# A change to a kernel

A Trainium2 kernel in raw Bass. Each change is traced through the code before it is run; then its result is given, and at the end why.

## The inputs

From the reference program:

~~~python
kernel_name = 'mk_gnn_ffn_d1_gnn_r8_cb85c2'
~~~

The reference program's inputs, by name, type and shape:

~~~text
x: float32 [384, 1024]
src: int32 [6144]
dst: int32 [6144]
edge_type_5: int32 [6144]
L0_gnn_edge_type_weights: float32 [4]
L0_gnn_wq: float32 [1024, 1024]
L0_gnn_bq: float32 [1024]
L0_gnn_wk: float32 [1024, 1024]
L0_gnn_bk: float32 [1024]
L0_gnn_wv: float32 [1024, 1024]
L0_gnn_bv: float32 [1024]
L0_gnn_wiq: float32 [1024, 1024]
L0_gnn_biq: float32 [1024]
L0_gnn_wik: float32 [1024, 1024]
L0_gnn_bik: float32 [1024]
L0_gnn_wiv: float32 [1024, 1024]
L0_gnn_biv: float32 [1024]
L0_gnn_wo: float32 [1024, 1024]
L0_gnn_bo: float32 [1024]
L0_ffn_q_w: float32 [1024, 1024]
L0_ffn_k_w: float32 [1024, 1024]
L0_ffn_v_w: float32 [64, 1024, 128]
L0_ffn_o_w: float32 [64, 128, 1024]
L0_ffn_sel_v_w: float32 [64, 1024]
L0_ffn_sel_o_w: float32 [64, 1024]
L0_ffn_route_scale: float32 [1]
~~~

## The kernel

This version passes the check below. Parts that the changes do not touch are left out, as marked.

~~~python
import concourse.bass as bass
from concourse import mybir
from contextlib import ExitStack
P = 128
N = 384
NT = N // P
D = 1024
KT = D // P
HALF = D // 2
EDGES = 6144
CHUNKS = EDGES // P
GD = 64
PAIRS = D // P
FH = 8
FE = 8
GROUPS = 2 * FH
EPS = 1e-5
GNN_SCALE = 1.0 / 8.0
FFN_SCALE = float(P) ** -0.5
NO_EDGE = -(2.0 ** 120)
RING = 3
U_PAIR = 3 * PAIRS
U_WO = U_PAIR + 3 * PAIRS
U_ROUTER = U_WO + 8
U_HEAD = U_ROUTER + 1
HEAD_UNITS = 12
BODY_UNITS = 18
U_LOOP = U_HEAD + HEAD_UNITS
U_LAST = U_LOOP + (FH - 1) * BODY_UNITS - 2
UNITS = U_LAST + 8
assert UNITS % RING == 0 and U_ROUTER % RING == 2 and BODY_UNITS % RING == 0
LN_BANKS = (6, 7, 3, 4, 5, 0)
WO_BANKS = ((3, 4, 5), (0, 1, 2))
LN_STEPS = 2 * NT
RF = 2
GF = 7
QF, KF = 5, 0
VF = ((2, 3, 4), (0, 1, 2))
SF = (5, 6, 7)
TF = (0, 1, 2)
TF_FIRST = (3, 4, 6)
OF = ((3, 4, 5), (6, 7, 3))
OF_LAST = ((0, 1, 2), (5, 6, 7))
CF = 4
PIECE = CHUNKS // PAIRS
class Tally:
    def __init__(self, sem):
        self.sem, self.n, self.turns = sem, 0, 0
    def add(self, instruction):
        instruction.then_inc(self.sem, 1)
        self.n += 1
    def value(self):
        return self.turns + self.n
    def enter(self, turn, per_turn):
        self.start, self.per_turn = self.n, per_turn
        self.turns = turn * per_turn
    def leave(self, turns):
        assert self.n - self.start == self.per_turn, (self.n - self.start, self.per_turn)
        self.n, self.turns = self.start + self.per_turn * turns, 0
def gnn_switch_kernel(nc, x_in, units, biases, bo, edge_type_weights, route_scale, edge_cols, src_row, dst_row, out):
    fp32, f32r, bf16 = mybir.dt.float32, mybir.dt.float32r, mybir.dt.bfloat16
    fp16, int32 = mybir.dt.float16, mybir.dt.int32
    ALU, ACT, AX = mybir.AluOpType, mybir.ActivationFunctionType, mybir.AxisListType.X
    ctx = ExitStack()
    with ctx:
        def sb(name, shape, dt):
            return ctx.enter_context(nc.sbuf_tensor(name, shape, dt))
        def sem(name):
            return ctx.enter_context(nc.semaphore(name))
# ... lines 70 to 96 left out
        S = scratch[:, 0:6 * N].rearrange("p (t n) -> p t n", t=6)
# ... lines 98 to 101 left out
        F = scratch[:, 3072:3072 + NT * N].rearrange("p (t n) -> p t n", t=NT)
# ... lines 103 to 131 left out
        neg_mx = sb("neg_mx", [P, 6], fp32)
        row_sum = sb("row_sum", [P, 6], fp32)
        inv_sum = sb("inv_sum", [P, 6], fp32)
        holds = sb("holds", [P, 6], fp32)
        best = sb("best", [P, 6, 3 * GROUPS], fp32)
        v_gate = sb("v_gate", [P, NT, FE], fp32)
        bank = [ctx.enter_context(nc.psum_tensor(f"bank{i}", [P, 512], fp32)) for i in range(8)]
        gate_rows_dram = nc.dram_tensor("gate_rows_scratch", (FH * FE, N), fp32).ap()
        raw_landed = [sem(f"raw_landed{s}") for s in range(RING)]
        hi_ready, unit_used = sem("hi_ready"), sem("unit_used")
        lo_ready = [sem(f"lo_ready{s}") for s in range(RING)]
        x0_landed = sem("x0_landed")
        x_landed = [sem(f"x_landed{t}") for t in range(NT)]
        consts_landed, bo_landed = sem("consts_landed"), sem("bo_landed")
        pool_consts, pool_step, dve_consts = sem("pool_consts"), sem("pool_step"), sem("dve_consts")
        var_ready, rstd_ready, normed_ready = sem("var_ready"), sem("rstd_ready"), sem("normed_ready")
        normed_T, hT_hi_done, hT_lo_done = sem("normed_T"), sem("hT_hi_done"), sem("hT_lo_done")
        tile_done, act_warm, last_normed = sem("tile_done"), sem("act_warm"), sem("last_normed")
        qkv_hi_done, qkv_lo_done = sem("qkv_hi_done"), sem("qkv_lo_done")
        rows_landed, keys_made = sem("rows_landed"), sem("keys_made")
        hot_ready, hot_used, counts_done = sem("hot_ready"), sem("hot_used"), sem("counts_done")
        etw_abs_ready, etw_exp, etw_exp1, etw_log = (sem("etw_abs_ready"), sem("etw_exp"), sem("etw_exp1"),
                                                     sem("etw_log"))
        picks_ready, picks_added = sem("picks_ready"), sem("picks_added")
        v2_cleared, mask_ready, dve_step = sem("v2_cleared"), sem("mask_ready"), sem("dve_step")
        q2_hi_done, q2_lo_done, k2_hi_done, k2_lo_done = (sem("q2_hi_done"), sem("q2_lo_done"), sem("k2_hi_done"),
                                                          sem("k2_lo_done"))
        v2T_ready, v2_back, v2_hi_done, v2_lo_done = (sem("v2T_ready"), sem("v2_back"), sem("v2_hi_done"),
                                                      sem("v2_lo_done"))
        scores_done, max_ready, exp_done, norm_done = (sem("scores_done"), sem("max_ready"), sem("exp_done"),
                                                       sem("norm_done"))
        probs_T, pT_hi_done, pT_lo_done = sem("probs_T"), sem("pT_hi_done"), sem("pT_lo_done")
        pair_out = sem("pair_out")
        oT_hi_done, oT_lo_done, bo_added = sem("oT_hi_done"), sem("oT_lo_done"), sem("bo_added")
        router_exp, gates_ready, gates_T, gateT_ready = (sem("router_exp"), sem("gates_ready"), sem("gates_T"),
                                                         sem("gateT_ready"))
        gates_stored, rows_ready = sem("gates_stored"), sem("rows_ready")
        fq_hi_done, fq_lo_done, fk_hi_done, fk_lo_done = (sem("fq_hi_done"), sem("fq_lo_done"), sem("fk_hi_done"),
                                                          sem("fk_lo_done"))
        v_gated, fv_hi_done, fv_lo_done = sem("v_gated"), sem("fv_hi_done"), sem("fv_lo_done")
        f_scores, f_max, f_exp, f_norm = sem("f_scores"), sem("f_max"), sem("f_exp"), sem("f_norm")
        f_probs_T, f_pT_hi, f_pT_lo = sem("f_probs_T"), sem("f_pT_hi"), sem("f_pT_lo")
        f_context, context_ready = sem("f_context"), sem("context_ready")
        gated_ready, gc_hi_done, gc_lo_done, out_added = (sem("gated_ready"), sem("gc_hi_done"), sem("gc_lo_done"),
                                                          sem("out_added"))
        out_stored = sem("out_stored")
        bo_row = mask8[:].rearrange("p t n -> p (t n)")[:, 0:D]
        x_tiles = x_in.rearrange("(t p) d -> p t d", p=P)
        out_tiles = out.rearrange("(t p) d -> p t d", p=P)
        block = ctx.enter_context(nc.Block())
        @block.sync
        def _(sp):
            def load_x(t):
                sp.dma_start(x[:, t, :], x_tiles[:, t, :]).then_inc(x_landed[t], 16)
            def load_first(s):
                sp.dma_start(w_raw[:, s, :], units[s]).then_inc(raw_landed[s], 16)
            for f in range(2):
                cols = slice(f * HALF, (f + 1) * HALF)
                sp.dma_start(x[:, 0, cols], x_tiles[:, 0, cols]).then_inc((x0_landed, x_landed[0])[f], 16)
            load_x(1)
            load_x(2)
            load_first(0)
            load_first(1)
            sp.dma_start(rows[:, 0, :], src_row[0].partition_broadcast(P)).then_inc(rows_landed, 16)
            sp.dma_start(rows[:, 1, :], dst_row[0].partition_broadcast(P)).then_inc(rows_landed, 16)
            load_first(2)
            sp.dma_start(bo_row, bo.partition_broadcast(P)).then_inc(bo_landed, 16)
            with sp.Fori(1, UNITS // RING) as turn:
                for s in range(RING):
                    sp.wait_ge(lo_ready[s], turn)
                    sp.dma_start(w_raw[:, s, :], units[turn * RING + s]).then_inc(raw_landed[s], 16)
            for f in range(2):
                for t in range(NT):
                    sp.wait_ge(out_added, 6 * FH + NT * f + t + 1)
                    sp.dma_start(out_tiles[:, t, f * HALF:(f + 1) * HALF],
                                 x[:, t, f * HALF:(f + 1) * HALF]).then_inc(out_stored, 16)
            sp.wait_ge(out_stored, 16 * 2 * NT)
        @block.gpsimd
        def _(pool):
            pool.memset(minus_half[:], -0.5).then_inc(pool_consts, 1)
            pool.memset(ident[:], 0.0).then_inc(pool_step, 1)
            pool.wait_ge(pool_step, 1)
            pool.affine_select(out=ident[:], in_=ident[:], compare_op=ALU.not_equal, fill=1.0, base=0,
                               pattern=[[-1, P]], channel_multiplier=1).then_inc(pool_consts, 1)
            def rstds_of(turn):
                for t in range(NT):
                    n = turn * NT + t + 1
                    pool.wait_ge(var_ready, n)
                    pool.tensor_tensor(rstd[:, t:t + 1], var_eps[:, t:t + 1], minus_half[:],
                                       ALU.pow).then_inc(pool_step, 1)
                    pool.wait_ge(pool_step, 4 + n)
                    pool.tensor_tensor(shift[:, t:t + 1], neg_mean[:, t:t + 1], rstd[:, t:t + 1],
                                       ALU.mult).then_inc(rstd_ready, 1)
            def make_lo(u, s):
                pool.wait_ge(hi_ready, u + 1)
                pool.tensor_tensor(w_lo[:, s, :], w_raw[:, s, :], w_hi[:, s, :].bitcast(fp32),
                                   ALU.subtract).then_inc(lo_ready[s], 1)
            pool.memset(later[:], 1.0).then_inc(pool_step, 1)
            pool.wait_ge(pool_step, 2)
            pool.affine_select(out=later[:], in_=later[:], compare_op=ALU.is_gt, fill=0.0, base=0,
                               pattern=[[1, P]], channel_multiplier=-1).then_inc(pool_consts, 1)
            pool.iota(iota_i, pattern=[[1, N]], base=0, channel_multiplier=0).then_inc(pool_consts, 1)
            pool.iota(chunk_base[:], pattern=[[4, CHUNKS]], base=32, channel_multiplier=0).then_inc(pool_consts, 1)
            for e in range(FE):
                pool.memset(desc[:, e:e + 1], float(FE - e)).then_inc(pool_consts, 1)
            pool.memset(eye_wide, 0.0).then_inc(pool_step, 1)
            pool.memset(eye_self[:], 0.0).then_inc(pool_step, 1)
            pool.wait_ge(pool_step, 4)
            pool.affine_select(out=eye_wide, in_=eye_wide, compare_op=ALU.not_equal, fill=1.0, base=2 * P,
                               pattern=[[-1, 5 * P]], channel_multiplier=1).then_inc(pool_consts, 1)
            pool.affine_select(out=eye_self[:], in_=eye_self[:], compare_op=ALU.not_equal, fill=2.0 ** (30 - 127),
                               base=0, pattern=[[-1, P]], channel_multiplier=1).then_inc(pool_consts, 1)
            pool.wait_ge(pool_consts, 1)
            rstds_of(0)
            with pool.Fori(0, U_PAIR // RING + 1) as turn:
                for s in (0, 2):
                    make_lo(turn * RING + s, s)
            pool.memset(v2_hi[:].bitcast(fp32), 0.0).then_inc(v2_cleared, 1)
            pool.memset(v2_lo[:].bitcast(fp32), 0.0).then_inc(v2_cleared, 1)
            pool.wait_ge(picks_ready, 2)
            pool.tensor_tensor(picked_3, picked_3, picked_2, ALU.add).then_inc(picks_added, 1)
            with pool.Fori(U_PAIR // RING + 1, U_HEAD // RING) as turn:
                for s in range(RING):
                    make_lo(turn * RING + s, s)
            rstds_of(1)
            with pool.Fori(U_HEAD // RING, UNITS // RING) as turn:
                for s in range(RING):
                    make_lo(turn * RING + s, s)
        @block.scalar
        def _(act):
            act.wait_ge(pool_consts, 1)
            act.activation(warm[:], minus_half[:], ACT.Exp).then_inc(act_warm, 1)
            for dst, src in ((bias[:], biases), (edge[:], edge_cols),
                             (etw[:], edge_type_weights.partition_broadcast(P)),
                             (rs[:], route_scale.partition_broadcast(P))):
                act.dma_start(dst, src).then_inc(consts_landed, 16)
            def hi_at(base, step, per):
                first, turn = base
                u = first + step
                s = u % RING
                landed = 16 * (u // RING + 1)
                act.wait_ge(raw_landed[s], turn * (16 * per // RING) + landed)
                act.wait_ge(unit_used, turn * per + (u - (RING - 1)))
                act.activation(w_hi[:, s, :], w_raw[:, s, :], ACT.Copy).then_inc(hi_ready, 1)
            def hi_fixed(u, fresh=False):
                s = u % RING
                act.wait_ge(raw_landed[s], 16 * (u // RING + 1))
                if not fresh:
                    act.wait_ge(unit_used, u - (RING - 1))
                act.activation(w_hi[:, s, :], w_raw[:, s, :], ACT.Copy).then_inc(hi_ready, 1)
            def normalise(turn, t):
                act.wait_ge(rstd_ready, turn * NT + t + 1)
                act.activation(normed[:, t, :], x[:, t, :], ACT.Identity, scale=rstd[:, t:t + 1],
                               bias=shift[:, t:t + 1]).then_inc(normed_ready, 1)
            def hT_his(turn, t):
                for f in range(2):
                    n = 2 * t + f
                    act.wait_ge(normed_T, turn * LN_STEPS + n + 1)
                    act.activation(hT_hi[:, 4 * f:4 * f + 4, t * P:(t + 1) * P],
                                   bank[LN_BANKS[n]][:].rearrange("p (k n) -> p k n", k=4),
                                   ACT.Copy).then_inc(hT_hi_done, 1)
            def load_rows(piece_words):
                act.dma_start(rows[:, 0, :], src_row[piece_words].partition_broadcast(P)).then_inc(rows_landed, 16)
                act.dma_start(rows[:, 1, :], dst_row[piece_words].partition_broadcast(P)).then_inc(rows_landed, 16)
            normalise(0, 0)
            normalise(0, 1)
            hi_fixed(0, fresh=True)
            hT_his(0, 0)
            hT_his(0, 1)
            hT_his(0, 2)
            hi_fixed(1, fresh=True)
            hi_fixed(2, fresh=True)
            act.wait_ge(etw_abs_ready, 1)
            act.activation(w8[:], etw_abs[:], ACT.Exp, scale=-1.0).then_inc(etw_exp, 1)
            act.wait_ge(etw_exp1, 1)
            act.activation(etw_abs[:], w8[:], ACT.Ln).then_inc(etw_log, 1)
            with act.Fori(0, PAIRS) as j:
                for i, dst in enumerate((qT_hi, kT_hi, vT_hi)):
                    act.wait_ge(unit_used, j * 3 + i + 1)
                    act.activation(dst[:, j, :], bank[i][:, 0:N], ACT.Identity,
                                   bias=bias[:, i, bass.ds(j, 1)]).then_inc(qkv_hi_done, 1)
                    hi_at((0, j), i + 3, 3)
                act.wait_ge(keys_made, j + 1)
                load_rows(j + 1)
            def q2_hi_of(turn, b):
                act.wait_ge(unit_used, U_PAIR + 1 + turn * 3)
                act.activation(q2_hi[:], bank[6][:, 0:N], ACT.Identity, bias=b).then_inc(q2_hi_done, 1)
            def k2_hi_of(turn, b, at=6):
                act.wait_ge(unit_used, U_PAIR + 2 + turn * 3)
                act.activation(k2_hi[:], bank[at][:, 0:N], ACT.Identity, bias=b).then_inc(k2_hi_done, 1)
            def v2_hi_of(pair):
                act.wait_ge(v2_back, pair + 1)
                act.activation(v2_hi.rearrange("p t (a d) -> p t a d", a=2)[:, :, :, 0:GD],
                               bank[7][:, 0:N].rearrange("p (t a d) -> p t a d", t=NT, a=2),
                               ACT.Copy).then_inc(v2_hi_done, 1)
            def pT_hi_of(pair, head, group=None):
                banks = NT * (head if group is None else group)
                for m in range(NT):
                    act.wait_ge(probs_T, pair * 6 + NT * head + m + 1)
                    act.activation(pT_hi[:, head, m, :], bank[banks + m][:, 0:N], ACT.Copy).then_inc(pT_hi_done, 1)
            def exp_of(pair, head):
                act.wait_ge(max_ready, pair * 2 + head + 1)
                for t in range(NT):
                    c = NT * head + t
                    act.activation(S[:, c, :], S[:, c, :], ACT.Exp, bias=neg_mx[:, c:c + 1],
                                   accum_out=row_sum[:, c:c + 1]).then_inc(exp_done, 1)
            def oT_hi_of(pair, at):
                act.wait_ge(pair_out, pair + 1)
                act.activation(oT_hi[:, at, :], bank[7][:, 0:N], ACT.Copy).then_inc(oT_hi_done, 1)
            q2_hi_of(0, bias[:, 3, 0:1])
            hi_fixed(U_PAIR + 3)
            k2_hi_of(0, bias[:, 4, 0:1], 0)
            hi_fixed(U_PAIR + 4)
            exp_of(0, 0)
            exp_of(0, 1)
            with act.Fori(1, PAIRS) as j:
                hi_at((U_PAIR, j), 2, 3)
                q2_hi_of(j, bias[:, 3, bass.ds(j, 1)])
                v2_hi_of(j - 1)
                pT_hi_of(j - 1, 0)
                hi_at((U_PAIR, j), 3, 3)
                pT_hi_of(j - 1, 1)
                k2_hi_of(j, bias[:, 4, bass.ds(j, 1)])
                hi_at((U_PAIR, j), 4, 3)
                oT_hi_of(j - 1, j - 1)
                exp_of(j, 0)
                exp_of(j, 1)
            hi_fixed(U_WO + 2)
            pT_hi_of(PAIRS - 1, 0)
            v2_hi_of(PAIRS - 1)
            hi_fixed(U_WO + 3)
            pT_hi_of(PAIRS - 1, 1, 0)
            hi_fixed(U_WO + 4)
            oT_hi_of(PAIRS - 1, PAIRS - 1)
            for u in range(U_WO + 5, U_ROUTER + 2):
                hi_fixed(u)
            normalise(1, 0)
            normalise(1, 1)
            hT_his(1, 0)
            normalise(1, 2)
            hT_his(1, 1)
            hT_his(1, 2)
            hi_fixed(U_ROUTER + 2)
            act.wait_ge(unit_used, U_ROUTER + 1)
            act.activation(route[:, 0].rearrange("p g e -> p (g e)"), bank[RF][:, 0:N], ACT.Exp,
                           scale=-1.0).then_inc(router_exp, 1)
            def f_hi_of(dst, b, done, need):
                act.wait_ge(unit_used, need)
                act.activation(dst[:], bank[b][:, 0:N], ACT.Copy).then_inc(done, 1)
            def f_exp_of(head):
                for t in range(NT):
                    act.wait_ge(f_max, head * NT + t + 1)
                    act.activation(F[:, t, :], bank[SF[t]][:, 0:N], ACT.Exp, bias=neg_mx[:, t:t + 1],
                                   scale=FFN_SCALE, accum_out=row_sum[:, t:t + 1]).then_inc(f_exp, 1)
            def fv_hi_of(head):
                act.wait_ge(v_gated, head * 6 + 6)
                act.activation(v2_hi[:, :, 0:P], v_sum, ACT.Copy).then_inc(fv_hi_done, 1)
            def f_pT_hi_of(head, banks=TF):
                for m in range(NT):
                    act.wait_ge(f_probs_T, head * NT + m + 1)
                    act.activation(pT_hi[:, 0, m, :], bank[banks[m]][:, 0:N], ACT.Copy).then_inc(f_pT_hi, 1)
            def context_of(head):
                act.wait_ge(f_context, head + 1)
                act.activation(context, bank[CF][:, 0:N], ACT.Copy).then_inc(context_ready, 1)
            def gc_hi_of(head, e):
                act.wait_ge(gated_ready, head * FE + e + 1)
                act.activation(gc_hi[:, e, :], gated[:, e % 2, :], ACT.Copy).then_inc(gc_hi_done, 1)
            def load_gate_rows(head):
                act.dma_start(gate_rows,
                              gate_rows_dram[bass.ds(head * FE, FE), :].partition_broadcast(P)).then_inc(rows_ready, 16)
            hi_fixed(U_HEAD + 2)
            hi_fixed(U_HEAD + 3)
            f_hi_of(q2_hi, QF, fq_hi_done, U_HEAD + 1)
            hi_fixed(U_HEAD + 4)
            f_hi_of(k2_hi, KF, fk_hi_done, U_HEAD + 2)
            hi_fixed(U_HEAD + 5)
            hi_fixed(U_HEAD + 6)
            hi_fixed(U_HEAD + 7)
            act.wait_ge(gateT_ready, 1)
            act.dma_start(gate_rows_dram, gateT).then_inc(gates_stored, 16)
            hi_fixed(U_HEAD + 8)
            f_exp_of(0)
            hi_fixed(U_HEAD + 9)
            act.wait_ge(gates_stored, 16)
            load_gate_rows(0)
            hi_fixed(U_HEAD + 10)
            hi_fixed(U_HEAD + 11)
            hi_fixed(U_HEAD + 12)
            f_pT_hi_of(0, TF_FIRST)
            fv_hi_of(0)
            hi_fixed(U_HEAD + 13)
            f_hi_of(q2_hi, QF, fq_hi_done, U_HEAD + 11)
            f_hi_of(k2_hi, KF, fk_hi_done, U_HEAD + 12)
            def switch_head(h, last=False):
                base = (U_LOOP - BODY_UNITS, h)
                def his(first, end):
                    for i in range(first, end):
                        hi_at(base, i, BODY_UNITS)
                his(2, 3)
                context_of(h - 1)
                for e in range(4):
                    gc_hi_of(h - 1, e)
                his(3, 4)
                gc_hi_of(h - 1, 4)
                gc_hi_of(h - 1, 5)
                his(4, 5)
                gc_hi_of(h - 1, 6)
                gc_hi_of(h - 1, 7)
                load_gate_rows(h)
                his(5, 7)
                f_exp_of(h)
                his(7, 11)
                fv_hi_of(h)
                his(11, 15)
                f_pT_hi_of(h)
                if not last:
                    his(15, 20)
                    f_hi_of(q2_hi, QF, fq_hi_done, h * BODY_UNITS + (U_LOOP - BODY_UNITS + 17))
                    f_hi_of(k2_hi, KF, fk_hi_done, h * BODY_UNITS + (U_LOOP - BODY_UNITS + 18))
            with act.Fori(1, FH - 1) as h:
                switch_head(h)
            switch_head(FH - 1, last=True)
# ... lines 454 to 464 left out
            gc_hi_of(FH - 1, 7)
            for u in range(U_LAST + 4, UNITS):
                hi_fixed(u)
        @block.vector
        def _(dve):
            step = Tally(dve_step)
            def settled():
                dve.wait_ge(step.sem, step.value())
            def layer_stats(t, f):
                step.add(dve.bn_stats(stats[:, t, f, :], x[:, t, f * HALF:(f + 1) * HALF]))
            def layer_moments(t):
                settled()
                step.add(dve.bn_aggr(moments[:, t, :], stats[:, t].rearrange("p f s -> p (f s)")))
                settled()
                step.add(dve.tensor_scalar(neg_mean[:, t:t + 1], moments[:, t, 0:1], -1.0, None, ALU.mult))
                dve.tensor_scalar(var_eps[:, t:t + 1], moments[:, t, 1:2], EPS, None, ALU.add).then_inc(var_ready, 1)
            def hT_los(turn, t):
                for f in range(2):
                    n = 2 * t + f
                    dve.wait_ge(hT_hi_done, turn * LN_STEPS + n + 1)
                    to = (slice(None), slice(4 * f, 4 * f + 4), slice(t * P, (t + 1) * P))
                    dve.tensor_tensor(hT_lo[to], bank[LN_BANKS[n]][:].rearrange("p (k n) -> p k n", k=4),
                                      hT_hi[to].bitcast(fp32), ALU.subtract).then_inc(hT_lo_done, 1)
# ... lines 488 to 499 left out
            for t in range(NT):
                hT_los(0, t)
            def make_lo(turn):
                dve.wait_ge(hi_ready, turn * RING + 2)
                dve.tensor_tensor(w_lo[:, 1, :], w_raw[:, 1, :], w_hi[:, 1, :].bitcast(fp32),
                                  ALU.subtract).then_inc(lo_ready[1], 1)
            make_lo(0)
            dve.wait_ge(pool_consts, 15)
            step.add(dve.tensor_copy(iota[:], iota_i))
# ... lines 509 to 526 left out
            def qkv_lo_of(j, i, dst, hi):
                dve.wait_ge(qkv_hi_done, j * 3 + i + 1)
                dve.scalar_tensor_tensor(dst[:, j, :], bank[i][:, 0:N], bias[:, i, bass.ds(j, 1)],
                                         hi[:, j, :].bitcast(fp32), ALU.add, ALU.subtract).then_inc(qkv_lo_done, 1)
            settled()
            with dve.Fori(0, PAIRS) as j:
                step.enter(j, 5)
                dve.wait_ge(rows_landed, j * 32 + 32)
# ... lines 535 to 554 left out
                qkv_lo_of(j, 1, kT_lo, kT_hi)
                make_lo(j + 1)
                qkv_lo_of(j, 2, vT_lo, vT_hi)
                of_j = bass.ds(j * P, P)
# ... lines 559 to 567 left out
            def split_lo(dst, src, hi, b, done):
                if b is None:
                    dve.tensor_tensor(dst, src, hi.bitcast(fp32), ALU.subtract).then_inc(done, 1)
                else:
                    dve.scalar_tensor_tensor(dst, src, b, hi.bitcast(fp32), ALU.add, ALU.subtract).then_inc(done, 1)
            def v2_lo_of(pair):
                dve.wait_ge(v2_hi_done, pair + 1)
                split_lo(v2_lo.rearrange("p t (a d) -> p t a d", a=2)[:, :, :, 0:GD],
                         bank[7][:, 0:N].rearrange("p (t a d) -> p t a d", t=NT, a=2),
                         v2_hi.rearrange("p t (a d) -> p t a d", a=2)[:, :, :, 0:GD], None, v2_lo_done)
            def pT_lo_of(pair, head, group=None):
                banks = NT * (head if group is None else group)
                for m in range(NT):
                    dve.wait_ge(pT_hi_done, pair * 6 + NT * head + m + 1)
                    split_lo(pT_lo[:, head, m, :], bank[banks + m][:, 0:N], pT_hi[:, head, m, :], None, pT_lo_done)
            def max_of(pair, head):
                for t in range(NT):
                    c = NT * head + t
                    dve.wait_ge(scores_done, pair * 6 + 2 * t + head + 1)
                    step.add(dve.memset(holds[:, c:c + 1], 0.0))
                    dve.wait_ge(mask_ready, 1)
                    step.add(dve.tensor_tensor_reduce(S[:, c, :], bank[c][:, 0:N], mask8[:, t, :], scale=GNN_SCALE,
                                                      scalar=-3e38, op0=ALU.add, op1=ALU.max,
                                                      accum_out=mx[:, c:c + 1]))
                settled()
                dve.tensor_scalar(neg_mx[:, NT * head:NT * head + NT], mx[:, NT * head:NT * head + NT], -1.0, None,
                                  ALU.mult).then_inc(max_ready, 1)
            def norm_of(pair, head):
                cs = slice(NT * head, NT * head + NT)
                dve.wait_ge(exp_done, pair * 6 + NT * head + NT)
                step.add(dve.reciprocal(inv_sum[:, cs], row_sum[:, cs]))
                settled()
                for c in range(NT * head, NT * head + NT):
                    dve.tensor_scalar(S[:, c, :], S[:, c, :], inv_sum[:, c:c + 1], None,
                                      ALU.mult).then_inc(norm_done, 1)
            def v2T_of(pair, b):
                dve.wait_ge(unit_used, pair * 3 + (U_PAIR + 3))
                dve.tensor_scalar(v2T, bank[7][:, 0:N], b, None, ALU.add).then_inc(v2T_ready, 1)
            def q2_lo_of(pair, b):
                dve.wait_ge(q2_hi_done, pair + 1)
                split_lo(q2_lo[:], bank[6][:, 0:N], q2_hi[:], b, q2_lo_done)
            def k2_lo_of(pair, b, at=6):
                dve.wait_ge(k2_hi_done, pair + 1)
                split_lo(k2_lo[:], bank[at][:, 0:N], k2_hi[:], b, k2_lo_done)
            def oT_lo_of(pair, at):
                dve.wait_ge(oT_hi_done, pair + 1)
                split_lo(oT_lo[:, at, :], bank[7][:, 0:N], oT_hi[:, at, :], None, oT_lo_done)
# ... lines 615 to 640 left out
            norm_of(0, 1)
            with dve.Fori(1, PAIRS) as j:
                step.enter(j - 1, 14)
                q2_lo_of(j, bias[:, 3, bass.ds(j, 1)])
# ... lines 645 to 659 left out
            def add_gnn(f, t):
                dve.tensor_tensor(x[:, t, f * HALF:(f + 1) * HALF], bank[WO_BANKS[f][t]][:, 0:HALF],
                                  x[:, t, f * HALF:(f + 1) * HALF], ALU.add).then_inc(out_added, 1)
# ... lines 663 to 678 left out
                hT_los(1, t)
            G = NT * GROUPS
            probs, ranked, pick1, rest, pick2 = (route[:, a] for a in range(5))
            top1, top2, rank, total, scale1, scale2 = (best[:, a, :] for a in range(6))
            def spread(a):
                return a.unsqueeze(2).to_broadcast([P, G, FE])
            dve.wait_ge(router_exp, 1)
            step.add(dve.tensor_scalar(ranked, probs, 1.0, None, ALU.add))
            settled()
            step.add(dve.reciprocal(probs, ranked))
            settled()
            for left, top, pick in ((probs, top1, pick1), (rest, top2, pick2)):
                step.add(dve.tensor_reduce(top, left, AX, ALU.max))
                settled()
                step.add(dve.tensor_tensor(ranked, left, spread(top), ALU.is_equal))
                settled()
                step.add(dve.tensor_tensor(ranked, ranked, desc[:].unsqueeze(1).to_broadcast([P, G, FE]), ALU.mult))
                settled()
                step.add(dve.tensor_reduce(rank, ranked, AX, ALU.max))
                settled()
                step.add(dve.tensor_tensor(pick, ranked, spread(rank), ALU.is_equal))
                settled()
                if pick is pick1:
                    step.add(dve.scalar_tensor_tensor(rest.rearrange("p g e -> p (g e)"),
                                                      pick1.rearrange("p g e -> p (g e)"), -2.0,
                                                      probs.rearrange("p g e -> p (g e)"), ALU.mult, ALU.add))
                    settled()
            step.add(dve.tensor_tensor(total, top1, top2, ALU.add))
            settled()
            step.add(dve.tensor_scalar(total, total, 1e-9, None, ALU.max))
            settled()
            step.add(dve.reciprocal(rank, total))
            settled()
            step.add(dve.tensor_tensor(scale1, top1, rank, ALU.mult))
            step.add(dve.tensor_tensor(scale2, top2, rank, ALU.mult))
            settled()
            step.add(dve.tensor_scalar(best[:, 4:6, :], best[:, 4:6, :], rs[:, 0:1], None, ALU.mult))
            settled()
            step.add(dve.tensor_tensor(pick1, pick1, spread(scale1), ALU.mult))
            step.add(dve.tensor_tensor(pick2, pick2, spread(scale2), ALU.mult))
            settled()
            dve.tensor_tensor(gates.rearrange("p t (g e) -> p (t g) e", e=FE), pick1, pick2,
                              ALU.add).then_inc(gates_ready, 1)
            def f_lo_of(dst, hi, b, hi_done, lo_done, head):
                dve.wait_ge(hi_done, head + 1)
                split_lo(dst[:], bank[b][:, 0:N], hi[:], None, lo_done)
            def gate_copy(head):
                step.add(dve.tensor_copy(v_gate[:], gates[:, :, bass.ds(head * FE, FE)]))
            def gate_values(head, g, need):
                dve.wait_ge(unit_used, need)
                for ts in ((0,), (1, 2)):
                    for e in range(4):
                        settled()
                        for t in ts:
                            src = bank[VF[g][t]][:, e * P:(e + 1) * P]
                            col = v_gate[:, t, 4 * g + e:4 * g + e + 1]
                            if g == 0 and e == 0:
                                ins = dve.tensor_scalar(v_sum[:, t, :], src, col, None, ALU.mult)
                            else:
                                ins = dve.scalar_tensor_tensor(v_sum[:, t, :], src, col, v_sum[:, t, :], ALU.mult,
                                                               ALU.add)
                            if e < 3:
                                step.add(ins)
                            else:
                                ins.then_inc(v_gated, 1)
                dve.wait_ge(v_gated, head * 6 + 3 * g + 3)
            def f_max_of(head):
                for t in range(NT):
                    dve.wait_ge(f_scores, head * NT + t + 1)
                    step.add(dve.tensor_reduce(mx[:, t:t + 1], bank[SF[t]][:, 0:N], AX, ALU.max))
                    settled()
                    dve.tensor_scalar(neg_mx[:, t:t + 1], mx[:, t:t + 1], -FFN_SCALE, None,
                                      ALU.mult).then_inc(f_max, 1)
            def f_norm_of(head):
                dve.wait_ge(f_exp, head * NT + NT)
                step.add(dve.reciprocal(inv_sum[:, 0:NT], row_sum[:, 0:NT]))
                settled()
                for t in range(NT):
                    dve.tensor_scalar(F[:, t, :], F[:, t, :], inv_sum[:, t:t + 1], None,
                                      ALU.mult).then_inc(f_norm, 1)
            def fv_lo_of(head):
                dve.wait_ge(fv_hi_done, head + 1)
                split_lo(v2_lo[:, :, 0:P], v_sum, v2_hi[:, :, 0:P], None, fv_lo_done)
            def f_pT_lo_of(head, banks=TF):
                for m in range(NT):
                    dve.wait_ge(f_pT_hi, head * NT + m + 1)
                    split_lo(pT_lo[:, 0, m, :], bank[banks[m]][:, 0:N], pT_hi[:, 0, m, :], None, f_pT_lo)
            def gate_context(head, e):
                if e == 0:
                    dve.wait_ge(context_ready, head + 1)
                    dve.wait_ge(rows_ready, head * 16 + 16)
                if e >= 2:
                    dve.wait_ge(gc_lo_done, head * FE + e - 1)
                dve.tensor_tensor(gated[:, e % 2, :], context, gate_rows[:, e, :], ALU.mult).then_inc(gated_ready, 1)
            def gc_lo_of(head, e):
                dve.wait_ge(gc_hi_done, head * FE + e + 1)
                split_lo(gc_lo[:, e, :], gated[:, e % 2, :], gc_hi[:, e, :], None, gc_lo_done)
            def gate_contexts(head, first=0, end=FE):
                if first == 0:
                    gate_context(head, 0)
                for e in range(first, end):
                    if e + 1 < FE:
                        gate_context(head, e + 1)
                    gc_lo_of(head, e)
            def add_out_tile(f, t, banks):
                dve.tensor_tensor(x[:, t, f * HALF:(f + 1) * HALF], bank[banks[t]][:, 0:HALF],
                                  x[:, t, f * HALF:(f + 1) * HALF], ALU.add).then_inc(out_added, 1)
            def add_out(f, need, banks):
                dve.wait_ge(unit_used, need)
                for t in range(NT):
                    add_out_tile(f, t, banks)
            dve.wait_ge(gates_ready, 1)
            gate_copy(0)
            f_lo_of(q2_lo, q2_hi, QF, fq_hi_done, fq_lo_done, 0)
            f_lo_of(k2_lo, k2_hi, KF, fk_hi_done, fk_lo_done, 0)
            dve.wait_ge(gates_T, 1)
            dve.tensor_copy(gateT, bank[GF][0:FH * FE, 0:N]).then_inc(gateT_ready, 1)
            gate_values(0, 0, U_HEAD + 6)
            f_max_of(0)
            f_norm_of(0)
            gate_values(0, 1, U_HEAD + 10)
            f_pT_lo_of(0, TF_FIRST)
            fv_lo_of(0)
            f_lo_of(q2_lo, q2_hi, QF, fq_hi_done, fq_lo_done, 1)
            f_lo_of(k2_lo, k2_hi, KF, fk_hi_done, fk_lo_done, 1)
            def switch_head(h, last=False):
                u = h * BODY_UNITS + (U_LOOP - BODY_UNITS)
                gate_copy(h)
                gate_contexts(h - 1)
                gate_values(h, 0, u + 4)
                f_max_of(h)
                f_norm_of(h)
                gate_values(h, 1, u + 8)
                fv_lo_of(h)
                dve.wait_ge(out_added, h * 6)
                add_out(0, u + 12, OF[0])
                f_pT_lo_of(h)
                if not last:
                    add_out(1, u + 16, OF[1])
                    f_lo_of(q2_lo, q2_hi, QF, fq_hi_done, fq_lo_done, h + 1)
                    f_lo_of(k2_lo, k2_hi, KF, fk_hi_done, fk_lo_done, h + 1)
            with dve.Fori(1, FH - 1) as h:
                step.enter(h - 1, 1 + 18 + 3 + 1)
                switch_head(h)
            step.leave(FH - 2)
            switch_head(FH - 1, last=True)
            gate_contexts(FH - 1, 0, 4)
            add_out(1, U_LAST, OF[1])
            gate_contexts(FH - 1, 4)
            dve.wait_ge(out_added, FH * 6)
            add_out(0, U_LAST + 4, OF_LAST[0])
            for t in range(NT):
                if t < NT - 1:
                    dve.wait_ge(tile_done, NT - 1 + t + 1)
                else:
                    dve.wait_ge(unit_used, UNITS)
                add_out_tile(1, t, OF_LAST[1])
        @block.tensor
        def _(pe):
            def three(dst, a_hi, a_lo, b_hi, b_lo, first, last):
                pe.matmul(dst, a_hi, b_hi, start=first, stop=False)
                pe.matmul(dst, a_hi, b_lo, start=False, stop=False)
                return pe.matmul(dst, a_lo, b_hi, start=False, stop=last)
            def unit_ready(turns, u):
                pe.wait_ge(lo_ready[u % RING], turns + (u // RING + 1))
                return u % RING
            def column_unit(turns, u, dst, b_hi, b_lo):
                s = unit_ready(turns, u)
                for k in range(KT):
                    c = slice(k * P, (k + 1) * P)
                    last = three(dst[:, 0:N], w_hi[:, s, c], w_lo[:, s, c], b_hi[:, k, :], b_lo[:, k, :], k == 0,
                                 k == KT - 1)
                last.then_inc(unit_used, 1)
            def row_unit(turns, u, banks, a_hi, a_lo, i, third=None, second_half=None):
                s = unit_ready(turns, u)
                for kk in range(2):
                    c = slice(kk * HALF, (kk + 1) * HALF)
                    if kk and second_half:
                        pe.wait_ge(*second_half)
                    for t in range(NT):
                        tok = slice(t * P, (t + 1) * P)
                        k = 2 * i + kk
                        if third and t == 2 and k == 0:
                            pe.wait_ge(*third)
                        last = three(bank[banks[t]][:, 0:HALF], a_hi[:, k, tok], a_lo[:, k, tok], w_hi[:, s, c],
                                     w_lo[:, s, c], k == 0, k == KT - 1)
                last.then_inc(unit_used, 1)
            def closing_row_unit(u, banks, a_hi, a_lo):
                s = unit_ready(0, u)
                for t in range(NT):
                    tok = slice(t * P, (t + 1) * P)
                    for kk in range(2):
                        c = slice(kk * HALF, (kk + 1) * HALF)
                        k = 6 + kk
                        last = three(bank[banks[t]][:, 0:HALF], a_hi[:, k, tok], a_lo[:, k, tok], w_hi[:, s, c],
                                     w_lo[:, s, c], False, k == KT - 1)
                    last.then_inc(unit_used if t == NT - 1 else tile_done, 1)
            def turn(dst, src):
                return pe.transpose(dst, src, ident[:])
            def normed_turns(turns, t):
                if turns == 0 and t == NT - 1:
                    pe.wait_ge(last_normed, 1)
                else:
                    pe.wait_ge(normed_ready, turns * (NT - 1) + t + 1)
                for f in range(2):
                    n = 2 * t + f
                    for kk in range(4):
                        k = 4 * f + kk
                        last = turn(bank[LN_BANKS[n]][:, kk * P:(kk + 1) * P], normed[:, t, k * P:(k + 1) * P])
                    last.then_inc(normed_T, 1)
            pe.wait_ge(pool_consts, 15)
            for t in range(NT):
                normed_turns(0, t)
            pe.wait_ge(hT_lo_done, LN_STEPS)
            def self_edges(first):
                for t in range(NT):
                    last = pe.matmul(bank[3 + t][:, 0:N], eye_self[:],
                                     eye_wide[:, (2 - t) * P:(5 - t) * P], start=first, stop=not first)
                return last
            self_edges(True).then_inc(hot_used, 1)
            with pe.Fori(0, PAIRS) as j:
                for i in range(3):
                    column_unit(j, i, bank[i], hT_hi, hT_lo)
                for c in range(PIECE):
                    pe.wait_ge(hot_ready, j * (2 * PIECE) + 2 * c + 2)
                    for t in range(NT):
                        last = pe.matmul(bank[3 + t][:, 0:N], hot[:, 0, c, t * P:(t + 1) * P], hot[:, 1, c, :],
                                         start=False, stop=False)
                last.then_inc(hot_used, 1)
                pe.wait_ge(qkv_lo_done, j * 3 + 3)
            self_edges(False).then_inc(counts_done, 1)
            def scores_of(pair):
                pe.wait_ge(q2_lo_done, pair + 1)
                pe.wait_ge(k2_lo_done, pair + 1)
                for t in range(NT):
                    tok = slice(t * P, (t + 1) * P)
                    for n, (a, b) in enumerate(((q2_hi, k2_hi), (q2_hi, k2_lo), (q2_lo, k2_hi))):
                        for head in range(2):
                            p = slice(GD * head, GD * head + GD)
                            last = pe.matmul(bank[NT * head + t][:, 0:N], a[p, tok], b[p, :], start=n == 0,
                                             stop=n == 2)
                            if n == 2:
                                last.then_inc(scores_done, 1)
            def probs_of(pair, head, group=None):
                banks = NT * (head if group is None else group)
                pe.wait_ge(norm_done, pair * 6 + NT * head + NT)
                for m in range(NT):
                    for t in range(NT):
                        last = turn(bank[banks + m][:, t * P:(t + 1) * P],
                                    S[:, NT * head + t, m * P:(m + 1) * P])
                    last.then_inc(probs_T, 1)
            def values_back(pair):
                pe.wait_ge(v2T_ready, pair + 1)
                for t in range(NT):
                    last = turn(bank[7][:, t * P:(t + 1) * P], v2T[:, t * P:(t + 1) * P])
                last.then_inc(v2_back, 1)
            def attend(pair):
                pe.wait_ge(v2_lo_done, pair + 1)
                pe.wait_ge(pT_lo_done, pair * 6 + 6)
                for head in range(2):
                    c = slice(GD * head, GD * head + P)
                    for m in range(NT):
                        last = three(bank[7][:, 0:N], v2_hi[:, m, c], v2_lo[:, m, c], pT_hi[:, head, m, :],
                                     pT_lo[:, head, m, :], head == 0 and m == 0, head == 1 and m == NT - 1)
                last.then_inc(pair_out, 1)
            column_unit(0, U_PAIR, bank[6], qT_hi, qT_lo)
            column_unit(0, U_PAIR + 1, bank[0], kT_hi, kT_lo)
            column_unit(0, U_PAIR + 2, bank[7], vT_hi, vT_lo)
            scores_of(0)
            pe.wait_ge(v2_cleared, 2)
            with pe.Fori(1, PAIRS) as j:
                pe.wait_ge(k2_lo_done, j)
                column_unit(j, U_PAIR, bank[6], qT_hi, qT_lo)
                values_back(j - 1)
                probs_of(j - 1, 0)
# ... lines 954 to 960 left out
            def project(n, second_half=None):
                row_unit(0, U_WO + n, WO_BANKS[n // 4], oT_hi, oT_lo, n % 4,
                         second_half=second_half)
# ... lines 964 to 976 left out
            def router(t):
                pe.wait_ge(hT_lo_done, LN_STEPS + 2 * t + 2)
                tok = slice(t * P, (t + 1) * P)
                for k in range(KT):
                    c = slice(k * P, (k + 1) * P)
                    s = U_ROUTER % RING
                    last = three(bank[RF][:, tok], hT_hi[:, k, tok], hT_lo[:, k, tok], w_hi[:, s, c], w_lo[:, s, c],
                                 k == 0, k == KT - 1)
                return last
# ... lines 986 to 993 left out
            def values_units(head, g, turns, u, experts=range(4), third=None):
                if g:
                    third = (v_gated, head * 6 + 1)
                for i in experts:
                    row_unit(turns, u + 4 * g + i, VF[g], hT_hi, hT_lo, i, third)
            def f_scores_of(head):
                pe.wait_ge(fq_lo_done, head + 1)
                pe.wait_ge(fk_lo_done, head + 1)
                for t in range(NT):
                    tok = slice(t * P, (t + 1) * P)
                    three(bank[SF[t]][:, 0:N], q2_hi[:, tok], q2_lo[:, tok], k2_hi[:], k2_lo[:], True,
                          True).then_inc(f_scores, 1)
            def f_probs_of(head, banks=TF):
                pe.wait_ge(f_norm, head * NT + NT)
                for m in range(NT):
                    for t in range(NT):
                        last = turn(bank[banks[m]][:, t * P:(t + 1) * P], F[:, t, m * P:(m + 1) * P])
                    last.then_inc(f_probs_T, 1)
            def f_attend(head):
                pe.wait_ge(fv_lo_done, head + 1)
                for m in range(NT):
                    pe.wait_ge(f_pT_lo, head * NT + m + 1)
                    last = three(bank[CF][:, 0:N], v2_hi[:, m, 0:P],
                                 v2_lo[:, m, 0:P], pT_hi[:, 0, m, :], pT_lo[:, 0, m, :], m == 0, m == NT - 1)
                last.then_inc(f_context, 1)
            def output_units(head, f, turns, u, parts=range(4)):
                for i in parts:
                    row_unit(turns, u + i, OF[f], gc_hi, gc_lo, i,
                             (out_added, head * 6 + 7) if f else None)
            column_unit(0, U_HEAD, bank[QF], hT_hi, hT_lo)
            column_unit(0, U_HEAD + 1, bank[KF], hT_hi, hT_lo)
            pe.wait_ge(router_exp, 1)
            values_units(0, 0, 0, U_HEAD + 2, range(3))
            pe.wait_ge(gates_ready, 1)
            for t in range(NT):
                last = turn(bank[GF][0:FH * FE, t * P:(t + 1) * P], gates[:, t, FH * FE:2 * FH * FE])
            last.then_inc(gates_T, 1)
            values_units(0, 0, 0, U_HEAD + 2, (3,))
            pe.wait_ge(gateT_ready, 1)
            f_scores_of(0)
            values_units(0, 1, 0, U_HEAD + 2)
            pe.wait_ge(v_gated, NT)
            f_probs_of(0, TF_FIRST)
            column_unit(0, U_HEAD + 10, bank[QF], hT_hi, hT_lo)
            pe.wait_ge(v_gated, 2 * NT)
            column_unit(0, U_HEAD + 11, bank[KF], hT_hi, hT_lo)
            pe.wait_ge(f_pT_lo, NT)
            f_attend(0)
            def switch_head(h, last=False):
                turns, u = h * (BODY_UNITS // RING), U_LOOP - BODY_UNITS
                pe.wait_ge(out_added, h * 6)
                values_units(h, 0, turns, u, third=(context_ready, h))
                f_scores_of(h)
                values_units(h, 1, turns, u)
                pe.wait_ge(v_gated, h * 6 + 3)
                pe.wait_ge(f_exp, h * NT + NT)
                pe.wait_ge(gc_lo_done, h * FE)
                output_units(h - 1, 0, turns, u + 8)
                pe.wait_ge(v_gated, h * 6 + 6)
                f_probs_of(h)
                output_units(h - 1, 1, turns, u + 12, range(2) if last else range(4))
                if not last:
                    pe.wait_ge(out_added, h * 6 + 3)
                    column_unit(turns, u + 16, bank[QF], hT_hi, hT_lo)
                    pe.wait_ge(f_pT_lo, h * NT + NT)
                    column_unit(turns, u + 17, bank[KF], hT_hi, hT_lo)
                pe.wait_ge(out_added, h * 6 + 2)
                f_attend(h)
                if last:
                    output_units(h - 1, 1, turns, u + 12, range(2, 4))
            with pe.Fori(1, FH - 1) as h:
                switch_head(h)
            switch_head(FH - 1, last=True)
# ... lines 1067 to 1077 left out
def kernel(**inputs):
    import numpy as np
    import concourse.bacc as bacc
    from concourse.bass_utils import run_bass_kernel_spmd
    a = {name: np.asarray(value) for name, value in inputs.items()}
    g = {name[len("L0_gnn_"):]: v for name, v in a.items() if name.startswith("L0_gnn_")}
    f = {name[len("L0_ffn_"):]: v for name, v in a.items() if name.startswith("L0_ffn_")}
    def column_units(w):
        o = w.shape[0] // P
        return w.reshape(o, P, KT, P).transpose(0, 3, 2, 1).reshape(o, P, D)
    def row_units(w):
        o = w.shape[1] // HALF
        return w.reshape(4, 2, P, o, HALF).transpose(3, 0, 2, 1, 4).reshape(o * 4, P, D)
    def by_turns(*lots):
        return np.stack(lots, axis=1).reshape(-1, P, D)
# ... lines 1093 to 1117 left out
    }
    assert arrays["units"].shape == (UNITS, P, D)
    arrays = {name: np.ascontiguousarray(v) for name, v in arrays.items()}
    nc = bacc.Bacc("TRN2", target_bir_lowering=False, num_devices=1)
    args = [nc.dram_tensor(f"in_{name}", v.shape, mybir.dt.from_np(v.dtype), kind="ExternalInput").ap()
            for name, v in arrays.items()]
    out = nc.dram_tensor("out_x", (N, D), mybir.dt.float32, kind="ExternalOutput").ap()
# ... lines 1125 to 1128 left out
~~~

## The check

Each version is built for the chip and then run in the instruction-level simulator with its race detector on. The run must end, and the outputs must be finite and agree with the reference within bounds. A version can fail by a data race, a semaphore race, a deadlock, NaN or inf, wrong values, a read of memory that it has not written, or a refusal by the build. The simulator fills memory that was never written with NaN and refuses most reads of bytes that still belong to an earlier tile. The race detector takes semaphore waits and drains, with what follows from them, as order. Queue order serves between TensorE's matmuls and transposes, except in the row-tile case below; on another engine it does not order a compute instruction's write after an earlier compute instruction's read, whatever the distance. It also counts as data races, when nothing orders them, two engines on one PSUM bank and 32-partition quadrant, reads included; two matmuls from different row tiles of one tiling mode into one bank and quadrant; and two Pool instructions in which different Q7 cores both read or both write the same 16 partitions, the cores being counted from each operand's start partition. A wait on an engine's compute instruction covers its earlier compute instructions. Most reads of SBUF or PSUM bytes last written under another tensor's name are refused, padding included.

## Change 1, to the kernel above

~~~diff
--- before.py
+++ after.py
@@ -254,8 +254,11 @@
                 for s in range(RING):
                     make_lo(turn * RING + s, s)
             rstds_of(1)
-            with pool.Fori(U_HEAD // RING, UNITS // RING) as turn:
+            with pool.Fori(U_HEAD // RING, U_LOOP // RING) as turn:
                 for s in range(RING):
+                    make_lo(turn * RING + s, s)
+            with pool.Fori(U_LOOP // RING, UNITS // RING) as turn:
+                for s in (0, 2):
                     make_lo(turn * RING + s, s)
         @block.scalar
         def _(act):
@@ -801,30 +804,42 @@
             fv_lo_of(0)
             f_lo_of(q2_lo, q2_hi, QF, fq_hi_done, fq_lo_done, 1)
             f_lo_of(k2_lo, k2_hi, KF, fk_hi_done, fk_lo_done, 1)
+            def lo_of(h, i):
+                make_lo(h * (BODY_UNITS // RING) + (U_LOOP - BODY_UNITS + i) // RING)
+            make_lo(U_LOOP // RING)
             def switch_head(h, last=False):
                 u = h * BODY_UNITS + (U_LOOP - BODY_UNITS)
                 gate_copy(h)
-                gate_contexts(h - 1)
+                gate_contexts(h - 1, 0, 5)
+                lo_of(h, 4)
+                gate_contexts(h - 1, 5)
                 gate_values(h, 0, u + 4)
                 f_max_of(h)
                 f_norm_of(h)
+                lo_of(h, 7)
                 gate_values(h, 1, u + 8)
                 fv_lo_of(h)
+                lo_of(h, 10)
                 dve.wait_ge(out_added, h * 6)
                 add_out(0, u + 12, OF[0])
+                lo_of(h, 13)
                 f_pT_lo_of(h)
+                lo_of(h, 16)
                 if not last:
                     add_out(1, u + 16, OF[1])
                     f_lo_of(q2_lo, q2_hi, QF, fq_hi_done, fq_lo_done, h + 1)
                     f_lo_of(k2_lo, k2_hi, KF, fk_hi_done, fk_lo_done, h + 1)
+                    lo_of(h, 19)
             with dve.Fori(1, FH - 1) as h:
                 step.enter(h - 1, 1 + 18 + 3 + 1)
                 switch_head(h)
             step.leave(FH - 2)
             switch_head(FH - 1, last=True)
-            gate_contexts(FH - 1, 0, 4)
+            gate_contexts(FH - 1, 0, 5)
+            lo_of(FH - 1, 19)
             add_out(1, U_LAST, OF[1])
-            gate_contexts(FH - 1, 4)
+            gate_contexts(FH - 1, 5)
+            lo_of(FH - 1, 22)
             dve.wait_ge(out_added, FH * 6)
             add_out(0, U_LAST + 4, OF_LAST[0])
             for t in range(NT):
~~~

### Trace

1. The diff, hunk by hunk.
 - Pool: the loop over turns `U_HEAD // RING` to `UNITS // RING` is split. Up to `U_LOOP // RING` it keeps all slots; after that it makes only slots 0 and 2 of `w_lo`, incrementing `lo_ready[0]` and `lo_ready[2]`.
 - Vector, before the loop: new `lo_of(h, i)` and one `make_lo(U_LOOP // RING)`, touching `w_raw`, `w_hi`, `w_lo` slot 1, `hi_ready`, `lo_ready[1]`.
 - Vector `switch_head`: `gate_contexts` is cut at 5; `lo_of` is called with 4, 7, 10, 13, 16, and with 19 if not last.
 - Vector tail: the cut moves from 4 to 5, with `lo_of(FH - 1, 19)` and `lo_of(FH - 1, 22)`.

2. Constants: U_PAIR = 24, U_WO = 48, U_ROUTER = 56, U_HEAD = 57, U_LOOP = 69, U_LAST = 69 + 126 - 2 = 193, UNITS = 201. Pool now makes slot 1 up to turn 22 (unit 67). The Vector engine must make turns 23 to 66, units 70, 73, ..., 199.

3. Coverage. The call before the loop gives turn 23. `lo_of(h, i)` gives `h * 6 + (51 + i) // 3`. For h = 1: i = 4, 7, 10, 13, 16, 19 give 24 to 29. For h = 2, i = 4 gives 30. For h = 6, i = 19 gives 59. For h = 7: 60, 61, 62, 63, 64, then 65 and 66 in the tail. Every turn appears once and in order, so no unit is lost or doubled. `make_lo` waits for `turn * RING + 2`, which is unit + 1 for unit 3·turn + 1: the correct half is awaited.

4. Can two engines' increments of `lo_ready[1]` meet one wait? Pool's last is turn 22. The Vector engine's turn 23 waits `hi_ready` 71; ScalarE's unit 70 waits `unit_used` 68, so unit 67 has been used, and PE waited `lo_ready[1]` 23 for it. Pool's increment is therefore ordered first. The same chain orders Pool's write of `w_lo[:, 1, :]`, PE's reads of it, and the Vector engine's new write.

5. Are the buffers of slot 1 safe afterwards? The refill DMA waits `lo_ready[1]`, so it follows the Vector read of `w_raw`. ScalarE rewrites `w_hi` slot 1 only after `unit_used` covers the unit, and PE used it only after `lo_ready[1]`. The load of `w_raw` is covered through ScalarE's `raw_landed` wait and `hi_ready`. Pool's remaining slots have their own cumulative waits, so dropping its slot 1 wait removes no needed order.

6. Operands: the Vector subtraction is the function already printed, all in SBUF at partition 0, and legal. `make_lo` adds nothing to `step`, so `step.enter(h - 1, 23)` still holds: 1 copy, 18 value steps, 3 maxima, 1 reciprocal. `lo_of` takes a loop value times 6 plus an integer, a linear form such as the other waits use.

7. Does the call before the loop block? ScalarE issues `hi_fixed(U_HEAD + 13)`, unit 70, before the two `f_hi_of` calls that the Vector engine has already awaited. It closes there.

8. Head h = 1, first part. `gate_contexts(0, 0, 5)` issues gated 0 to 5 and low parts 0 to 4. ScalarE: i = 2, context, parts 0 to 3, i = 3, parts 4 and 5, then `his(4, 5)`. Part 5 needs `gated_ready` 6, which has been issued. The hi of i = 4 needs i = 1 used; its low half is turn 23, already made. So `lo_of(h, 4)` is released, and parts 6 and 7 follow. A cut at 4 would have left part 5 ungated; the cut at 5 suffices. `gate_context(h - 1, 6)` still waits for low part 4.

9. `lo_of(h, 7)`: ScalarE reaches `his(7, 11)` after `f_exp_of`, whose maxima precede on the Vector queue. The hi of i = 7 needs i = 4 used; PE has its low half, and its third-tile wait `v_gated` h·6 + 1 was met by `gate_values(h, 0)`. `gate_values(h, 1, u + 8)` then needs i = 7 used, whose low half has just been made.

10. `lo_of(h, 10)` comes after `fv_lo_of`. ScalarE's `fv_hi_of` follows hi of i = 10, needing i = 7 used: met. PE reaches i = 10 after `v_gated` h·6 + 3, `f_exp` and `gc_lo_done` h·8, all met. `add_out(0, u + 12)` needs i = 11, so i = 10's low half precedes it on the Vector queue as required.

11. `lo_of(h, 13)`: the hi of i = 13 needs i = 10 used, and i = 14 needs i = 11; both hold before `f_pT_hi_of`. `lo_of(h, 16)` comes after `f_pT_lo_of`; hi of i = 16 needs i = 13 used, whose low half is there and whose `out_added` wait was met by the first tile of `add_out(0)`. `add_out(1, u + 16)` needs i = 15, in slot 0.

12. `lo_of(h, 19)`: hi of i = 19 is in `his(15, 20)` and needs i = 16 used, with `out_added` h·6 + 3 and the low half of i = 16 both given earlier. Heads 2 and 6 are the same with 6 more turns per head; for h = 2, PE's opening `out_added` 12 was given by head 1. No cycle in the loop.

13. Last head, `lo_of(7, 16)`: unit 193, waiting `hi_ready` 194. Its hi needs units to 190 used, which is i = 13, before PE's `f_attend(7)`. ScalarE's order for units 192 to 196 is in the left-out lines 454 to 464. It must put hi 193 before part 0 of head 7, since `gate_contexts(7, 0, 5)` follows on the Vector queue. Nothing printed contradicts that.

14. Tail, `lo_of(7, 19)`: unit 196, whose hi needs unit 193 used. Unit 193 reads parts 0 and 1, whose low halves are done by then, and writes banks 0, 1, 2, read out by `f_pT_lo_of`. It needs no bank of the following `add_out(1, U_LAST)`. Hi 196 has to come before part 6 on ScalarE, as gated 6 now comes later; the order is left out, and so is PE's closing. On the printed lines no cycle is formed.

15. `lo_of(7, 22)`: unit 199. The printed ScalarE loop runs from U_LAST + 4 = 197 after part 7, and all parts have been gated. Hi 199 needs unit 196 used, with its low half at turn 65 and low parts 6 and 7 done. `add_out(1)` has freed banks 6 and 7 for 197 onward. `add_out(0, U_LAST + 4)` is needed by nothing in that chain.

16. Weighing: the riskiest access is the `w_lo` slot 1 write at the handover, closed by ScalarE's `act.wait_ge(unit_used, u - (RING - 1))` together with `hi_ready`. An open risk is a deadlock in the tail, if the hidden ScalarE order puts hi 196 after part 6. The printed lines show no fault, so the forecast is a pass.

Verdict before the run: it passes the check (chance of passing: 73 in 100).

### Result

The version passed the check. It also gave the right result on a Trainium2 chip.

## Why change 1 passed

A near version deadlocked:

~~~text
DeadlockException: Deadlock detected!
simulate(): machine quiescent with 21 timeline(s) still parked — deadlock:
  core 0 I-1543: parked on SemWait { wait: SyncWait { sync_type: semaphore, id: 103, ant_name: Some("hi_ready"), wait_mode: sem_ge_reg, wait_value: None, wait_reg: Some("DVE_tmp_1540") }, receive_overhead_ns: 7 }
  core 0 I-238: parked on SemWait { wait: SyncWait { sync_type: semaphore, id: 103, ant_name: Some("hi_ready"), wait_mode: sem_ge_reg, wait_value: None, wait_reg: Some("Pool_tmp_235") }, receive_overhead_ns: 35 }
[cut]
~~~

From that version to this one:

~~~diff
--- before.py
+++ after.py
@@ -811,7 +811,7 @@
                 u = h * BODY_UNITS + (U_LOOP - BODY_UNITS)
                 gate_copy(h)
-                gate_contexts(h - 1, 0, 4)
+                gate_contexts(h - 1, 0, 5)
                 lo_of(h, 4)
-                gate_contexts(h - 1, 4)
+                gate_contexts(h - 1, 5)
                 gate_values(h, 0, u + 4)
                 f_max_of(h)
@@ -836,8 +836,8 @@
             step.leave(FH - 2)
             switch_head(FH - 1, last=True)
-            gate_contexts(FH - 1, 0, 4)
+            gate_contexts(FH - 1, 0, 5)
             lo_of(FH - 1, 19)
             add_out(1, U_LAST, OF[1])
-            gate_contexts(FH - 1, 4)
+            gate_contexts(FH - 1, 5)
             lo_of(FH - 1, 22)
             dve.wait_ge(out_added, FH * 6)
~~~

The weakest place is `lo_of(h, 4)` on the Vector queue. ScalarE makes the high half of i = 4 in `his(4, 5)`, which stands behind `gc_hi_of(h - 1, 5)`. That call waits for `gated_ready` of part 5. `gate_contexts(h - 1, 0, 5)` issues gated parts 0 to 5 and low parts 0 to 4, so ScalarE can reach `his(4, 5)` before the Vector engine waits.

The near version's `gate_contexts(h - 1, 0, 4)` issues gated parts 0 to 4 only. For h = 1, `gc_hi_of(0, 5)` needs `gated_ready` 6 and gets 5, while the Vector engine, in `make_lo(24)`, waits for `hi_ready` 74. Part 5 is behind that wait: a cycle.

The message shows `hi_ready` with `DVE_tmp_1540` and `Pool_tmp_235`. A register-held value points to the loop rather than the last head, whose turn is a constant; the trip is not named, so h = 1 is likely. Pool is probably stalled behind the same missing high half. That the tail cut at 4 would also hang is not run separately.

The rule comes from the code's in-order queues and waits: everything ScalarE needs before the awaited high half must be issued ahead of the Vector wait. The chip run also gave the right result.

The trace in hindsight. Step 8 decided it: it found that the cut at 5 suffices and that a cut at 4 leaves part 5 ungated, which is the near version's deadlock.

Step 11 is false in one detail: for i = 13 it says "whose `out_added` wait was met". The wait needs `k == 0`, so it stands in i = 12, with value h·6 + 1. The first tile of `add_out(0)` meets it, so the conclusion stands.

Steps 13 and 14, and part of 15, rested on left-out ScalarE and PE lines. The pass settles their doubt about a tail deadlock.

To carry over. When work that waits on another engine is inserted into an in-order queue, list what that engine must finish before the awaited increment, and check that this queue issues all of it before the new wait.
